# Gated recurrent scan with residual: single-slot hidden state, double-buffered output, rolled TensorE step loop, input projections gathered at block ends, and a new gate order

A Trainium2 kernel in raw Bass, reviewed for correctness before it was run.

## The reference

~~~python
import numpy as np
import jax
import jax.numpy as jnp
def _softmax(x, axis=-1):
    return jax.nn.softmax(x, axis=axis)
def _gelu(x):
    return jax.nn.gelu(x, approximate=True)
def _silu(x):
    return jax.nn.silu(x)
def _sigmoid(x):
    return jax.nn.sigmoid(x)
def _layernorm(x, axis=-1, eps=1e-05):
    m = jnp.mean(x, axis=axis, keepdims=True)
    v = jnp.var(x, axis=axis, keepdims=True)
    return (x - m) / jnp.sqrt(v + eps)
def _scatter_add(tgt, idx, src, axis=0):
    return tgt.at[idx].add(src)
def _segment_sum(src, seg, n):
    return jax.ops.segment_sum(src, seg, n)
kernel_name = 'mk_cond_resid_d1_seqx_r2_0a40cd'
def setup_inputs(seed: int=0):
    np.random.seed(seed)
    _w = jnp.asarray
    def _rec_inputs():
        import jax
        import jax.numpy as jnp
        _rk = jax.random.key(seed)
        x = -0.000125 + 0.9999 * jax.random.normal(jax.random.fold_in(_rk, 1), (8, 512, 512), jnp.float32)
        _lenS = 512 - jax.random.randint(jax.random.fold_in(_rk, 7), (8,), 0, max(1, 512 // 4) + 1, jnp.int32)
        _lenS2 = 512 - jax.random.randint(jax.random.fold_in(_rk, 8), (8,), 0, max(1, 512 // 4) + 1, jnp.int32)
        cond_1024 = -0.00493535 + 1.00056 * jax.random.normal(jax.random.fold_in(_rk, 11), (8, 512), jnp.float32)
        return (x, cond_1024)
    x, cond_1024 = _rec_inputs()
    def _L0_cond_setup():
        import jax, jax.numpy as jnp
        import numpy as np
        INPUT_DIM = 512
        LATENT_DIM = 512
        key = jax.random.key(seed)
        ks = jax.random.split(key, 8)
        B, T = (64, 256)
        concat_dim = INPUT_DIM + LATENT_DIM
        s = lambda fan_in: 1.0 / np.sqrt(fan_in)
        return {'x': jax.random.normal(ks[0], (B, T, INPUT_DIM), dtype=jnp.float32), 'h0': jax.random.normal(ks[1], (B, LATENT_DIM), dtype=jnp.float32), 'w_W': jax.random.uniform(ks[2], (concat_dim, 2 * LATENT_DIM), jnp.float32, -s(concat_dim), s(concat_dim)), 'w_b': jax.random.uniform(ks[3], (2 * LATENT_DIM,), jnp.float32, -s(concat_dim), s(concat_dim)), 'wx_W': jax.random.uniform(ks[4], (INPUT_DIM, LATENT_DIM), jnp.float32, -s(INPUT_DIM), s(INPUT_DIM)), 'wx_b': jax.random.uniform(ks[5], (LATENT_DIM,), jnp.float32, -s(INPUT_DIM), s(INPUT_DIM)), 'wh_W': jax.random.uniform(ks[6], (LATENT_DIM, LATENT_DIM), jnp.float32, -s(LATENT_DIM), s(LATENT_DIM)), 'wh_b': jax.random.uniform(ks[7], (LATENT_DIM,), jnp.float32, -s(LATENT_DIM), s(LATENT_DIM))}
    _L0_cond_all = _L0_cond_setup()
    _L0_cond_in = {k: v for k, v in _L0_cond_all.items() if k in ('w_W', 'w_b', 'wx_W', 'wx_b', 'wh_W', 'wh_b')}
    del _L0_cond_all
    return {'x': x, 'cond_1024': cond_1024, 'L0_cond_w_W': _L0_cond_in['w_W'], 'L0_cond_w_b': _L0_cond_in['w_b'], 'L0_cond_wx_W': _L0_cond_in['wx_W'], 'L0_cond_wx_b': _L0_cond_in['wx_b'], 'L0_cond_wh_W': _L0_cond_in['wh_W'], 'L0_cond_wh_b': _L0_cond_in['wh_b']}
def reference(x, cond_1024, L0_cond_w_W, L0_cond_w_b, L0_cond_wx_W, L0_cond_wx_b, L0_cond_wh_W, L0_cond_wh_b):
    import jax
    import jax.numpy as jnp
    def _L0_cond_ref(x, h0, w_W, w_b, wx_W, wx_b, wh_W, wh_b):
        import jax, jax.numpy as jnp
        import numpy as np
        INPUT_DIM = 512
        LATENT_DIM = 512
        xT = jnp.swapaxes(x, 0, 1)
        def step(h, x_t):
            fused = jax.nn.sigmoid(jnp.concatenate([x_t, h], axis=-1) @ w_W + w_b)
            hidden_state, output_state = jnp.split(fused, 2, axis=-1)
            memory_state = x_t @ wx_W + wx_b + hidden_state * (h @ wh_W + wh_b)
            h_new = output_state * h + (1.0 - output_state) * jnp.tanh(memory_state)
            return (h_new, h_new)
        _, hs = jax.lax.scan(step, h0, xT)
        return jnp.swapaxes(hs, 0, 1)
    x = x + _L0_cond_ref(x, cond_1024, L0_cond_w_W, L0_cond_w_b, L0_cond_wx_W, L0_cond_wx_b, L0_cond_wh_W, L0_cond_wh_b)
    return x
_drawn_inputs = setup_inputs
def setup_inputs(seed=0):
    import zlib
    import numpy as np
    out = dict(_drawn_inputs(seed))
    spreads = {}
    factors = {'L0_cond_w_b': 25.789, 'L0_cond_wx_b': 2.765, 'L0_cond_wh_b': 5.617}
    for name, (base, spread) in spreads.items():
        noise = np.random.default_rng([zlib.crc32(name.encode()), seed]).standard_normal(out[name].shape)
        drawn = base * np.exp(spread * noise) if base else spread * noise
        out[name] = jnp.asarray(drawn.astype(out[name].dtype))
    for name, factor in factors.items():
        out[name] = (out[name] * factor).astype(out[name].dtype)
    return out
~~~

## The kernel before

This version passed the check below.

~~~python
import concourse.bass as bass
from concourse import mybir
from contextlib import ExitStack
F32 = mybir.dt.float32
BF16 = mybir.dt.bfloat16
ALU = mybir.AluOpType
ACT = mybir.ActivationFunctionType
AX = mybir.AxisListType
P = 128
Q = 32
def build(nc, x, h0, w_W, w_b, wx_W, wx_b, wh_W, wh_b, out):
    KC, T, B = x.shape[1], x.shape[2], x.shape[3]
    D = KC * P
    GATES = 3
    R, Z, M = range(GATES)
    N = GATES * D
    PARTS = 3
    HALVES = 2
    HC = KC // HALVES
    HB = HC * B
    STEPS = 16
    BLOCKS = T // STEPS
    TOK = STEPS * B
    SLOTS = PARTS + 1
    UNITS = GATES * KC
    Y_HALF = STEPS // 2
    x_list = [(u, k) for u in range(UNITS) for k in range(KC)]
    X_PER_STEP = len(x_list) // STEPS
    X_PLAN = [x_list[X_PER_STEP * s:X_PER_STEP * (s + 1)] for s in range(STEPS)]
    X_ENDS = [[u for u, k in plan if k == KC - 1] for plan in X_PLAN]
    assert X_ENDS[STEPS - 1] == [UNITS - 1]
    ctx = ExitStack()
    with ctx:
        def sb(name, shape, dt):
            return ctx.enter_context(nc.sbuf_tensor(name, shape, dt))
        def sem(name):
            return ctx.enter_context(nc.semaphore(name))
        def halves(name):
            return [sem(f"{name}{o}") for o in range(HALVES)]
        x_sb = sb("x_sb", [P, KC, T * B + B], F32)
        wx = sb("wx", [P, KC, N], F32)
        wh_rest = sb("wh_rest", [P, KC, N], F32)
        wh = sb("wh", [P, PARTS, KC, N], BF16)
        bias_x = sb("bias_x", [P, UNITS], F32)
        bias_h = sb("bias_h", [P, KC], F32)
        xg = sb("xg", [P, 2, STEPS, GATES, HALVES, HB], F32)
        xg_0 = sb("xg_0", [P, 1, 1, GATES, HALVES, HB], F32)
        h = sb("h", [P, PARTS, STEPS, KC, B], F32)
        y = sb("y", [P, KC, STEPS, B], F32)
        pre = sb("pre", [P, HALVES, 2, HB], F32)
        r_gate = sb("r_gate", [P, HALVES, HB], F32)
        z_gate = sb("z_gate", [P, HALVES, HB], F32)
        one_minus_z = sb("one_minus_z", [P, HALVES, HB], F32)
        zh = sb("zh", [P, HALVES, HB], F32)
        m_terms = sb("m_terms", [P, HALVES, HC, SLOTS + 1, B], F32)
        m_pre = sb("m_pre", [P, HALVES, HB], F32)
        n_tanh = sb("n_tanh", [P, HALVES, HB], F32)
        zn = sb("zn", [P, HALVES, HB], F32)
        ps = ctx.enter_context(nc.psum_tensor("ps", [P, 8, 512], F32))
        X_BANK = GATES * HALVES
        def bank(o, g):
            return GATES * o + g
        def slots(o, g):
            return ps[:, bank(o, g), 0:HC * SLOTS * B].rearrange("p (c s b) -> p c s b", c=HC, s=SLOTS)
        h_bf = h[:, :, :, :, :].bitcast(BF16)
        def h_half(part, s, o):
            return h[:, part, s, HC * o:HC * (o + 1), :]
        def h_half_top(part, s, o):
            return h_bf[:, part, s, HC * o:HC * (o + 1), 1::2]
        def cb(ap):
            return ap.rearrange("p (c b) -> p c b", c=HC)
        bias_loaded = sem("bias_loaded")
        h0_loaded = sem("h0_loaded")
        wh_loaded = [sem(f"wh_loaded{k}") for k in range(KC)]
        wx_loaded = sem("wx_loaded")
        x_loaded = sem("x_loaded")
        y_stored = sem("y_stored")
        first_cut = [sem(f"first_cut{k}") for k in range(KC)]
        next_cut = [sem(f"next_cut{k}") for k in range(KC)]
        rest_left = [sem(f"rest_left{k}") for k in range(KC)]
        start_rest = sem("start_rest")
        product = [[sem(f"product{o}{g}") for g in range(GATES)] for o in range(HALVES)]
        x_product = sem("x_product")
        pre_ready = [[sem(f"pre_ready{o}{g}") for g in (R, Z)] for o in range(HALVES)]
        m_scaled = halves("m_scaled")
        m_pre_ready = halves("m_pre_ready")
        zn_ready = halves("zn_ready")
        h_written = halves("h_written")
        rest1_written = halves("rest1_written")
        h_ready = halves("h_ready")
        r_ready = halves("r_ready")
        z_ready = halves("z_ready")
        omz_ready = halves("omz_ready")
        tanh_ready = halves("tanh_ready")
        refilled = halves("refilled")
        cm_placed = sem("cm_placed")
        xg_ready = sem("xg_ready")
        xg_0_ready = sem("xg_0_ready")
        x_padded = sem("x_padded")
        zh_ready = halves("zh_ready")
        xm_placed = halves("xm_placed")
        y_early = sem("y_early")
        y_late = sem("y_late")
        block = ctx.enter_context(nc.Block())
        def held(eng, value):
            return value if isinstance(value, int) else eng.snap(value)
        @block.sync
        def _(sp):
            sp.sem_inc(y_stored, 16)
            sp.dma_start(h[:, 0, STEPS - 1, :, :], h0).then_inc(h0_loaded, 16)
            sp.dma_start(bias_x[:, 0:2 * KC], w_b).then_inc(bias_loaded, 16)
            sp.dma_start(bias_x[:, 2 * KC:3 * KC], wx_b).then_inc(bias_loaded, 16)
            sp.dma_start(bias_h[:, :], wh_b).then_inc(bias_loaded, 16)
            x_flat = x.rearrange("p c t b -> p c (t b)")
            out_flat = out.rearrange("p c t b -> p c (t b)")
            for i in range(2):
                sp.dma_start(x_sb[:, :, i * TOK:(i + 1) * TOK], x_flat[:, :, i * TOK:(i + 1) * TOK])\
                    .then_inc(x_loaded, 16)
            def load_wh(k):
                sp.dma_start(wh_rest[:, k, 0:2 * D], w_W[D + k * P:D + (k + 1) * P, :]).then_inc(wh_loaded[k], 16)
                sp.dma_start(wh_rest[:, k, 2 * D:N], wh_W[k * P:(k + 1) * P, :]).then_inc(wh_loaded[k], 16)
            for k in range(KC // 2):
                load_wh(k)
            for k in range(KC):
                sp.dma_start(wx[:, k, 0:2 * D], w_W[k * P:(k + 1) * P, :]).then_inc(wx_loaded, 16)
                sp.dma_start(wx[:, k, 2 * D:N], wx_W[k * P:(k + 1) * P, :]).then_inc(wx_loaded, 16)
            for k in range(KC // 2, KC):
                load_wh(k)
            with sp.Fori(2, BLOCKS) as i:
                sp.wait_ge(x_loaded, sp.snap(i * 16))
                cols = bass.ds(sp.snap(i * TOK), TOK)
                sp.dma_start(x_sb[:, :, cols], x_flat[:, :, cols]).then_inc(x_loaded, 16)
            sp.wait_ge(x_loaded, BLOCKS * 16)
            sp.sem_inc(x_loaded, 16)
            with sp.Fori(0, BLOCKS) as i:
                done = sp.snap(i + 2)
                sp.wait_ge(y_early, done)
                sp.wait_ge(y_late, done)
                sp.dma_start(out_flat[:, :, bass.ds(sp.snap(i * TOK), TOK)],
                             y[:, :, :, :].rearrange("p c t b -> p c (t b)")).then_inc(y_stored, 16)
            sp.wait_ge(y_stored, 16 * (BLOCKS + 1))
        @block.tensor
        def _(pe):
            def x_products(plan, i_next, unit0):
                for u, k in plan:
                    g, c = divmod(u, KC)
                    if k == 0 and not (isinstance(unit0, int) and unit0 + u < 2):
                        pe.wait_ge(xg_ready, unit0 + (u - 1))
                    first = isinstance(i_next, int)
                    cols = slice(0, B + TOK) if first else bass.ds(i_next * TOK + B, TOK)
                    mm = pe.matmul(ps[:, X_BANK + u % 2, 0 if first else B:B + TOK],
                                   wx[:, k, g * D + c * P:g * D + (c + 1) * P], x_sb[:, k, cols],
                                   start=(k == 0), stop=(k == KC - 1))
                    if k == KC - 1:
                        mm.then_inc(x_product, 1)
            def products(o, g, chunks, ks, s):
                for ci in chunks:
                    col = g * D + (HC * o + ci) * P
                    for k in ks:
                        for part in range(PARTS):
                            for q in range(0, P, Q):
                                mm = pe.matmul(ps[q:q + Q, bank(o, g), ci * SLOTS * B:(ci * SLOTS + PARTS) * B],
                                               wh[:, part, k, col + q:col + q + Q],
                                               h_bf[:, :, s - 1 if s else STEPS - 1, k, 1::2],
                                               start=(ci == 0 and k == 0 and part == 0),
                                               stop=(ci == HC - 1 and k == KC - 1 and part == PARTS - 1),
                                               skip_group_check=True, tile_position=(0, q))
                return mm
            ALL, FIRST, SECOND = range(HC), range(HC), range(HC, KC)
            def step(t0, s):
                nxt = held(pe, t0 + (s + 1))
                pe.wait_ge(h_ready[0], nxt)
                pe.wait_ge(refilled[0], nxt)
                products(0, R, ALL, FIRST, s)
                products(0, Z, ALL, FIRST, s)
                products(0, M, ALL, FIRST, s)
                pe.wait_ge(refilled[1], nxt)
                products(1, R, ALL, FIRST, s)
                products(1, Z, range(1), FIRST, s)
                pe.wait_ge(h_ready[1], nxt)
                for g in range(GATES):
                    products(0, g, ALL, SECOND, s).then_inc(product[0][g], 1)
                products(1, Z, range(1, HC), FIRST, s)
                products(1, M, ALL, FIRST, s)
                for g in range(GATES):
                    products(1, g, ALL, SECOND, s).then_inc(product[1][g], 1)
            pe.wait_ge(x_loaded, 2 * 16)
            pe.wait_ge(x_padded, 1)
            pe.wait_ge(wx_loaded, 2 * KC * 16)
            x_products(x_list, 0, 0)
            for k in range(KC):
                pe.wait_ge(first_cut[k], 1)
                pe.wait_ge(next_cut[k], PARTS - 1)
            pe.wait_ge(cm_placed, 1)
            with nc.Fori(0, BLOCKS - 1, engines=(mybir.EngineType.PE,), hint_back_edge=True) as i:
                t0 = pe.snap(i * STEPS)
                nxt_block = pe.snap(i + 1)
                unit0 = pe.snap(i * UNITS + UNITS)
                pe.wait_ge(x_loaded, pe.snap(t0 + 3 * 16))
                for s in range(STEPS):
                    step(t0, s)
                    x_products(X_PLAN[s], nxt_block, unit0)
            for s in range(STEPS):
                step(STEPS * (BLOCKS - 1), s)
        @block.scalar
        def _(act):
            def refill(o, addends):
                src = addends[:, :, R:Z + 1, o, :].rearrange("p a g (c b) -> p (a g) c b", c=HC)
                dst = ps[:, bank(o, R):bank(o, Z) + 1, 0:HC * SLOTS * B] \
                    .rearrange("p g (c s b) -> p g c s b", c=HC, s=SLOTS)[:, :, :, PARTS, :]
                act.activation(dst, src, ACT.Copy).then_inc(refilled[o], 1)
            def empty_0(u):
                g, c = divmod(u, KC)
                o, ci = divmod(c, HC)
                act.wait_ge(x_product, u + 1)
                act.activation(xg_0[:, 0, 0, g, o, ci * B:(ci + 1) * B], ps[:, X_BANK + u % 2, 0:B],
                               ACT.Identity, bias=bias_x[:, u:u + 1]).then_inc(xg_0_ready, 1)
            def empty(u, which, unit0):
                g, c = divmod(u, KC)
                o, ci = divmod(c, HC)
                act.wait_ge(x_product, unit0 + (u + 1))
                act.wait_ge(bias_loaded, 3 * 16)
                dst = xg[:, which, :, g, o, ci * B:(ci + 1) * B].rearrange("p a t b -> p (a t) b")
                act.activation(dst, ps[:, X_BANK + u % 2, B:B + TOK].rearrange("p (t b) -> p t b", b=B),
                               ACT.Identity, bias=bias_x[:, u:u + 1]).then_inc(xg_ready, 1)
            def step(t0, s, this, other, unit0, last):
                nxt = held(act, t0 + (s + 1))
                if s == 0:
                    empty(UNITS - 1, this, unit0 - UNITS)
                elif not last:
                    for u in X_ENDS[s - 1]:
                        empty(u, other, unit0)
                for o in range(HALVES):
                    act.wait_ge(pre_ready[o][R], nxt)
                    act.activation(r_gate[:, o, :], pre[:, o, R, :], ACT.Sigmoid).then_inc(r_ready[o], 1)
                    act.wait_ge(pre_ready[o][Z], nxt)
                    act.activation(z_gate[:, o, :], pre[:, o, Z, :], ACT.Sigmoid).then_inc(z_ready[o], 1)
                    act.activation(one_minus_z[:, o, :], pre[:, o, Z, :], ACT.Sigmoid, scale=-1.0)\
                        .then_inc(omz_ready[o], 1)
                    if s == 0 and o == 0:
                        act.wait_ge(xg_ready, unit0)
                    act.wait_ge(m_pre_ready[o], nxt)
                    act.activation(n_tanh[:, o, :], m_pre[:, o, :], ACT.Tanh).then_inc(tanh_ready[o], 1)
                    if not (last and s == STEPS - 1):
                        refill(o, xg[:, this, s])
            act.wait_ge(bias_loaded, 3 * 16)
            act.activation(n_tanh[:, 0, 0:KC], bias_h[:, :], ACT.Sigmoid)
            for o in range(HALVES):
                cm = bias_h[:, HC * o:HC * (o + 1)].unsqueeze(2).to_broadcast([P, HC, B])
                last_cm = act.activation(slots(o, M)[:, :, PARTS, :], cm, ACT.Copy)
            last_cm.then_inc(cm_placed, 1)
            def cut_part(part, k):
                act.wait_ge(rest_left[k], part)
                act.activation(wh[:, part, k, :], wh_rest[:, k, :], ACT.Copy).then_inc(next_cut[k], 1)
            for part, k in ((1, 0), (1, 1), (2, 0), (2, 1)):
                cut_part(part, k)
            cuts = {5: [(1, 2)], 8: [(1, 3), (2, 2)], 10: [(2, 3)]}
            for u in range(UNITS):
                empty_0(u)
                if u < UNITS - 1:
                    empty(u, slice(0, 1), 0)
                for part, k in cuts.get(u, []):
                    cut_part(part, k)
            act.wait_ge(xg_0_ready, UNITS)
            for o in range(HALVES):
                refill(o, xg_0[:, :, 0])
            with nc.Fori(0, BLOCKS - 1, engines=(mybir.EngineType.Activation,), hint_back_edge=True) as i:
                t0 = act.snap(i * STEPS)
                this = bass.ds(act.snap(i % 2), 1)
                other = bass.ds(act.snap((i + 1) % 2), 1)
                unit0 = act.snap(i * UNITS + UNITS)
                for s in range(STEPS):
                    step(t0, s, this, other, unit0, False)
            final = slice((BLOCKS - 1) % 2, (BLOCKS - 1) % 2 + 1)
            for s in range(STEPS):
                step(STEPS * (BLOCKS - 1), s, final, None, UNITS * BLOCKS, True)
        @block.vector
        def _(dve):
            def gate_sum(o, g, nxt):
                dve.wait_ge(product[o][g], nxt)
                dve.tensor_reduce(cb(pre[:, o, g, :]), slots(o, g).rearrange("p c s b -> p c b s"),
                                  AX.X, ALU.add).then_inc(pre_ready[o][g], 1)
            def m_scale(o, nxt):
                dve.wait_ge(product[o][M], nxt)
                dve.wait_ge(r_ready[o], nxt)
                r = cb(r_gate[:, o, :]).unsqueeze(2).to_broadcast([P, HC, SLOTS, B])
                dve.tensor_tensor(m_terms[:, o, :, 0:SLOTS, :], slots(o, M), r, ALU.mult).then_inc(m_scaled[o], 1)
            def m_sum(o, nxt):
                dve.wait_ge(m_scaled[o], nxt)
                dve.wait_ge(xm_placed[o], nxt)
                dve.tensor_reduce(cb(m_pre[:, o, :]), m_terms[:, o, :, :, :].rearrange("p c s b -> p c b s"),
                                  AX.X, ALU.add).then_inc(m_pre_ready[o], 1)
            def scale_n(o, nxt):
                dve.wait_ge(omz_ready[o], nxt)
                dve.wait_ge(tanh_ready[o], nxt)
                dve.tensor_tensor(zn[:, o, :], one_minus_z[:, o, :], n_tanh[:, o, :], ALU.mult)\
                    .then_inc(zn_ready[o], 1)
            def write_h(o, s, nxt):
                dve.wait_ge(zn_ready[o], nxt)
                dve.wait_ge(zh_ready[o], nxt)
                dve.tensor_tensor(h_half(0, s, o), cb(zn[:, o, :]), cb(zh[:, o, :]), ALU.add)\
                    .then_inc(h_written[o], 1)
            def write_rest1(o, s, nxt):
                dve.wait_ge(h_written[o], nxt)
                dve.tensor_tensor(h_half(1, s, o), h_half(0, s, o), h_half_top(0, s, o), ALU.subtract)\
                    .then_inc(rest1_written[o], 1)
            def write_rest2(o, s, nxt):
                dve.wait_ge(rest1_written[o], nxt)
                dve.tensor_tensor(h_half(2, s, o), h_half(1, s, o), h_half_top(1, s, o), ALU.subtract)\
                    .then_inc(h_ready[o], 1)
            def step(t0, i, s):
                nxt = held(dve, t0 + (s + 1))
                if s == 0:
                    dve.wait_ge(y_early, held(dve, i + 1))
                if s == Y_HALF:
                    dve.wait_ge(y_late, held(dve, i + 1))
                gate_sum(0, R, nxt)
                gate_sum(0, Z, nxt)
                m_scale(0, nxt)
                m_sum(0, nxt)
                gate_sum(1, R, nxt)
                scale_n(0, nxt)
                write_h(0, s, nxt)
                gate_sum(1, Z, nxt)
                write_rest1(0, s, nxt)
                m_scale(1, nxt)
                write_rest2(0, s, nxt)
                m_sum(1, nxt)
                scale_n(1, nxt)
                write_h(1, s, nxt)
                write_rest1(1, s, nxt)
                write_rest2(1, s, nxt)
            S = STEPS - 1
            dve.wait_ge(h0_loaded, 16)
            for o in range(HALVES):
                dve.tensor_tensor(h_half(1, S, o), h_half(0, S, o), h_half_top(0, S, o), ALU.subtract)\
                    .then_inc(start_rest, 1)
            for o in range(HALVES):
                dve.wait_ge(start_rest, o + 1)
                dve.tensor_tensor(h_half(2, S, o), h_half(1, S, o), h_half_top(1, S, o), ALU.subtract)\
                    .then_inc(h_ready[o], 1)
            def take_off(part, k):
                dve.tensor_tensor(wh_rest[:, k, :], wh_rest[:, k, :], wh[:, part, k, :], ALU.subtract)\
                    .then_inc(rest_left[k], 1)
            for k in range(KC):
                dve.wait_ge(wh_loaded[k], 2 * 16)
                dve.tensor_copy(wh[:, 0, k, :], wh_rest[:, k, :]).then_inc(first_cut[k], 1)
                dve.wait_ge(first_cut[k], 1)
                take_off(0, k)
                if k % 2:
                    for k1 in (k - 1, k):
                        dve.wait_ge(next_cut[k1], 1)
                        take_off(1, k1)
            with nc.Fori(0, BLOCKS - 1, engines=(mybir.EngineType.DVE,), hint_back_edge=True) as i:
                t0 = dve.snap(i * STEPS)
                for s in range(STEPS):
                    step(t0, i, s)
            for s in range(STEPS):
                step(STEPS * (BLOCKS - 1), BLOCKS - 1, s)
        @block.gpsimd
        def _(pool):
            def place_xm(o, addends):
                pool.tensor_copy(m_terms[:, o, :, SLOTS, :],
                                 addends[:, :, M, o, :].rearrange("p a (c b) -> p (a c) b", c=HC))\
                    .then_inc(xm_placed[o], 1)
            def add_x(s0, base, early_or_late):
                cols = base + s0 * B
                xs = x_sb[:, :, cols:cols + Y_HALF * B] if isinstance(cols, int) else \
                    x_sb[:, :, bass.ds(cols, Y_HALF * B)]
                pool.tensor_tensor(y[:, :, s0:s0 + Y_HALF, :],
                                   xs.rearrange("p c (t b) -> p c t b", b=B),
                                   h[:, 0, s0:s0 + Y_HALF, :, :].rearrange("p t c b -> p c t b"), ALU.add)\
                    .then_inc(early_or_late, 1)
            def step(t0, s, this, unit0, last):
                nxt = held(pool, t0 + (s + 1))
                for o in range(HALVES):
                    if s == 0 and o == 0:
                        pool.wait_ge(xg_ready, unit0)
                    pool.wait_ge(z_ready[o], nxt)
                    pool.tensor_tensor(cb(zh[:, o, :]), cb(z_gate[:, o, :]), h_half(0, s - 1 if s else STEPS - 1, o),
                                       ALU.mult).then_inc(zh_ready[o], 1)
                    if not (last and s == STEPS - 1):
                        pool.wait_ge(m_pre_ready[o], nxt)
                        pool.wait_ge(xg_0_ready, UNITS)
                        place_xm(o, xg[:, this, s])
                if s % Y_HALF == Y_HALF - 1:
                    pool.wait_ge(h_written[0], nxt)
                    pool.wait_ge(h_written[1], nxt)
                    if s == Y_HALF - 1:
                        pool.wait_ge(y_stored, held(pool, t0 + 16))
                    pool.wait_ge(x_loaded, 16)
                    add_x(s + 1 - Y_HALF, t0 * B, y_early if s < Y_HALF else y_late)
            pool.memset(x_sb[:, :, T * B:T * B + B], 0.0).then_inc(x_padded, 1)
            pool.sem_inc(y_early, 1)
            pool.sem_inc(y_late, 1)
            pool.wait_ge(xg_0_ready, UNITS)
            for o in range(HALVES):
                place_xm(o, xg_0[:, :, 0])
            with nc.Fori(0, BLOCKS - 1, engines=(mybir.EngineType.Pool,), hint_back_edge=True) as i:
                t0 = pool.snap(i * STEPS)
                this = bass.ds(pool.snap(i % 2), 1)
                unit0 = pool.snap(i * UNITS + UNITS)
                for s in range(STEPS):
                    step(t0, s, this, unit0, False)
            final = slice((BLOCKS - 1) % 2, (BLOCKS - 1) % 2 + 1)
            for s in range(STEPS):
                step(STEPS * (BLOCKS - 1), s, final, UNITS * BLOCKS, True)
def kernel(x, cond_1024, L0_cond_w_W, L0_cond_w_b, L0_cond_wx_W, L0_cond_wx_b, L0_cond_wh_W, L0_cond_wh_b):
    import numpy as np
    import concourse.bacc as bacc
    from concourse.bass_utils import run_bass_kernel_spmd
    x, cond = np.asarray(x), np.asarray(cond_1024)
    B, T, D = x.shape
    KC = D // P
    def columns(v):
        return np.ascontiguousarray(np.asarray(v).reshape(-1, P).transpose(1, 0))
    arrays = {
        "x": np.ascontiguousarray(x.reshape(B, T, KC, P).transpose(3, 2, 1, 0)),
        "h0": np.ascontiguousarray(cond.reshape(B, KC, P).transpose(2, 1, 0)),
        "w_W": np.ascontiguousarray(L0_cond_w_W),
        "w_b": columns(L0_cond_w_b),
        "wx_W": np.ascontiguousarray(L0_cond_wx_W),
        "wx_b": columns(L0_cond_wx_b),
        "wh_W": np.ascontiguousarray(L0_cond_wh_W),
        "wh_b": columns(L0_cond_wh_b),
    }
    nc = bacc.Bacc("TRN2", target_bir_lowering=False, num_devices=1)
    args = {n: nc.dram_tensor(f"in_{n}", a.shape, F32, kind="ExternalInput").ap() for n, a in arrays.items()}
    out = nc.dram_tensor("out_h", (P, KC, T, B), F32, kind="ExternalOutput").ap()
    build(nc, out=out, **args)
    r = run_bass_kernel_spmd(nc, [{f"in_{n}": a for n, a in arrays.items()}], core_ids=[0])
    got = r.results[0]["out_h"]
    return np.ascontiguousarray(got.transpose(3, 2, 1, 0).reshape(B, T, D))
~~~

## The change

The hidden state shrinks from one slot per step in a block to a single slot that is overwritten every step, and a new `h_read` semaphore tells VectorE when TensorE has finished with the first half. The residual add on GpSimd now runs once per step into a two-block `y`, so that one block is stored while the next is filled. TensorE runs its step as a rolled inner loop, and the next block's input projections are computed and emptied in one group after a block's sixteen steps. Gates go in the order R, M, Z so that the reset-scaled memory term starts earlier.

~~~diff
--- before.py
+++ after.py
@@ -22,14 +22,9 @@
     BLOCKS = T // STEPS
     TOK = STEPS * B
     SLOTS = PARTS + 1
     UNITS = GATES * KC
-    Y_HALF = STEPS // 2
     x_list = [(u, k) for u in range(UNITS) for k in range(KC)]
-    X_PER_STEP = len(x_list) // STEPS
-    X_PLAN = [x_list[X_PER_STEP * s:X_PER_STEP * (s + 1)] for s in range(STEPS)]
-    X_ENDS = [[u for u, k in plan if k == KC - 1] for plan in X_PLAN]
-    assert X_ENDS[STEPS - 1] == [UNITS - 1]
     ctx = ExitStack()
     with ctx:
         def sb(name, shape, dt):
             return ctx.enter_context(nc.sbuf_tensor(name, shape, dt))
@@ -44,10 +39,10 @@
         bias_x = sb("bias_x", [P, UNITS], F32)
         bias_h = sb("bias_h", [P, KC], F32)
         xg = sb("xg", [P, 2, STEPS, GATES, HALVES, HB], F32)
         xg_0 = sb("xg_0", [P, 1, 1, GATES, HALVES, HB], F32)
-        h = sb("h", [P, PARTS, STEPS, KC, B], F32)
-        y = sb("y", [P, KC, STEPS, B], F32)
+        h = sb("h", [P, PARTS, KC, B], F32)
+        y = sb("y", [P, 2, KC, STEPS, B], F32)
         pre = sb("pre", [P, HALVES, 2, HB], F32)
         r_gate = sb("r_gate", [P, HALVES, HB], F32)
         z_gate = sb("z_gate", [P, HALVES, HB], F32)
         one_minus_z = sb("one_minus_z", [P, HALVES, HB], F32)
@@ -61,13 +56,13 @@
         def bank(o, g):
             return GATES * o + g
         def slots(o, g):
             return ps[:, bank(o, g), 0:HC * SLOTS * B].rearrange("p (c s b) -> p c s b", c=HC, s=SLOTS)
-        h_bf = h[:, :, :, :, :].bitcast(BF16)
-        def h_half(part, s, o):
-            return h[:, part, s, HC * o:HC * (o + 1), :]
-        def h_half_top(part, s, o):
-            return h_bf[:, part, s, HC * o:HC * (o + 1), 1::2]
+        h_bf = h[:, :, :, :].bitcast(BF16)
+        def h_half(part, o):
+            return h[:, part, HC * o:HC * (o + 1), :]
+        def h_half_top(part, o):
+            return h_bf[:, part, HC * o:HC * (o + 1), 1::2]
         def cb(ap):
             return ap.rearrange("p (c b) -> p c b", c=HC)
         bias_loaded = sem("bias_loaded")
         h0_loaded = sem("h0_loaded")
@@ -98,17 +93,17 @@
         xg_0_ready = sem("xg_0_ready")
         x_padded = sem("x_padded")
         zh_ready = halves("zh_ready")
         xm_placed = halves("xm_placed")
-        y_early = sem("y_early")
-        y_late = sem("y_late")
+        y_added = sem("y_added")
+        h_read = halves("h_read")
         block = ctx.enter_context(nc.Block())
         def held(eng, value):
             return value if isinstance(value, int) else eng.snap(value)
         @block.sync
         def _(sp):
-            sp.sem_inc(y_stored, 16)
-            sp.dma_start(h[:, 0, STEPS - 1, :, :], h0).then_inc(h0_loaded, 16)
+            sp.sem_inc(y_stored, 2 * 16)
+            sp.dma_start(h[:, 0, :, :], h0).then_inc(h0_loaded, 16)
             sp.dma_start(bias_x[:, 0:2 * KC], w_b).then_inc(bias_loaded, 16)
             sp.dma_start(bias_x[:, 2 * KC:3 * KC], wx_b).then_inc(bias_loaded, 16)
             sp.dma_start(bias_h[:, :], wh_b).then_inc(bias_loaded, 16)
             x_flat = x.rearrange("p c t b -> p c (t b)")
@@ -132,14 +127,13 @@
                 sp.dma_start(x_sb[:, :, cols], x_flat[:, :, cols]).then_inc(x_loaded, 16)
             sp.wait_ge(x_loaded, BLOCKS * 16)
             sp.sem_inc(x_loaded, 16)
             with sp.Fori(0, BLOCKS) as i:
-                done = sp.snap(i + 2)
-                sp.wait_ge(y_early, done)
-                sp.wait_ge(y_late, done)
+                sp.wait_ge(y_stored, sp.snap(i * 16 + 2 * 16))
+                sp.wait_ge(y_added, sp.snap(i * STEPS + STEPS))
                 sp.dma_start(out_flat[:, :, bass.ds(sp.snap(i * TOK), TOK)],
-                             y[:, :, :, :].rearrange("p c t b -> p c (t b)")).then_inc(y_stored, 16)
-            sp.wait_ge(y_stored, 16 * (BLOCKS + 1))
+                             y[:, bass.ds(sp.snap(i % 2), 1)].rearrange("p a c t b -> p (a c) (t b)")).then_inc(y_stored, 16)
+            sp.wait_ge(y_stored, 16 * (BLOCKS + 2))
         @block.tensor
         def _(pe):
             def x_products(plan, i_next, unit0):
                 for u, k in plan:
@@ -152,39 +146,37 @@
                                    wx[:, k, g * D + c * P:g * D + (c + 1) * P], x_sb[:, k, cols],
                                    start=(k == 0), stop=(k == KC - 1))
                     if k == KC - 1:
                         mm.then_inc(x_product, 1)
-            def products(o, g, chunks, ks, s):
-                for ci in chunks:
+            def products(o, g, ks):
+                for ci in range(HC):
                     col = g * D + (HC * o + ci) * P
                     for k in ks:
                         for part in range(PARTS):
                             for q in range(0, P, Q):
                                 mm = pe.matmul(ps[q:q + Q, bank(o, g), ci * SLOTS * B:(ci * SLOTS + PARTS) * B],
-                                               wh[:, part, k, col + q:col + q + Q],
-                                               h_bf[:, :, s - 1 if s else STEPS - 1, k, 1::2],
+                                               wh[:, part, k, col + q:col + q + Q], h_bf[:, :, k, 1::2],
                                                start=(ci == 0 and k == 0 and part == 0),
                                                stop=(ci == HC - 1 and k == KC - 1 and part == PARTS - 1),
                                                skip_group_check=True, tile_position=(0, q))
                 return mm
-            ALL, FIRST, SECOND = range(HC), range(HC), range(HC, KC)
-            def step(t0, s):
-                nxt = held(pe, t0 + (s + 1))
+            FIRST, SECOND = range(HC), range(HC, KC)
+            def step(nxt):
+                pe.wait_ge(refilled[0], nxt)
                 pe.wait_ge(h_ready[0], nxt)
-                pe.wait_ge(refilled[0], nxt)
-                products(0, R, ALL, FIRST, s)
-                products(0, Z, ALL, FIRST, s)
-                products(0, M, ALL, FIRST, s)
+                for g in (R, M, Z):
+                    products(0, g, FIRST)
                 pe.wait_ge(refilled[1], nxt)
-                products(1, R, ALL, FIRST, s)
-                products(1, Z, range(1), FIRST, s)
                 pe.wait_ge(h_ready[1], nxt)
-                for g in range(GATES):
-                    products(0, g, ALL, SECOND, s).then_inc(product[0][g], 1)
-                products(1, Z, range(1, HC), FIRST, s)
-                products(1, M, ALL, FIRST, s)
-                for g in range(GATES):
-                    products(1, g, ALL, SECOND, s).then_inc(product[1][g], 1)
+                products(0, R, SECOND).then_inc(product[0][R], 1)
+                products(0, M, SECOND).then_inc(product[0][M], 1)
+                products(0, Z, SECOND).then_inc(product[0][Z], 1)
+                products(1, R, FIRST)
+                products(1, R, SECOND).then_inc(product[1][R], 1)
+                products(1, M, FIRST)
+                products(1, Z, FIRST).then_inc(h_read[0], 1)
+                products(1, M, SECOND).then_inc(product[1][M], 1)
+                products(1, Z, SECOND).then_inc(product[1][Z], 1)
             pe.wait_ge(x_loaded, 2 * 16)
             pe.wait_ge(x_padded, 1)
             pe.wait_ge(wx_loaded, 2 * KC * 16)
             x_products(x_list, 0, 0)
@@ -195,14 +187,14 @@
             with nc.Fori(0, BLOCKS - 1, engines=(mybir.EngineType.PE,), hint_back_edge=True) as i:
                 t0 = pe.snap(i * STEPS)
                 nxt_block = pe.snap(i + 1)
                 unit0 = pe.snap(i * UNITS + UNITS)
+                with nc.Fori(0, STEPS, engines=(mybir.EngineType.PE,), hint_back_edge=True) as j:
+                    step(pe.snap(t0 + j + 1))
                 pe.wait_ge(x_loaded, pe.snap(t0 + 3 * 16))
-                for s in range(STEPS):
-                    step(t0, s)
-                    x_products(X_PLAN[s], nxt_block, unit0)
-            for s in range(STEPS):
-                step(STEPS * (BLOCKS - 1), s)
+                x_products(x_list, nxt_block, unit0)
+            with nc.Fori(STEPS * (BLOCKS - 1), STEPS * BLOCKS, engines=(mybir.EngineType.PE,), hint_back_edge=True) as t:
+                step(pe.snap(t + 1))
         @block.scalar
         def _(act):
             def refill(o, addends):
                 src = addends[:, :, R:Z + 1, o, :].rearrange("p a g (c b) -> p (a g) c b", c=HC)
@@ -224,26 +216,31 @@
                 act.activation(dst, ps[:, X_BANK + u % 2, B:B + TOK].rearrange("p (t b) -> p t b", b=B),
                                ACT.Identity, bias=bias_x[:, u:u + 1]).then_inc(xg_ready, 1)
             def step(t0, s, this, other, unit0, last):
                 nxt = held(act, t0 + (s + 1))
-                if s == 0:
-                    empty(UNITS - 1, this, unit0 - UNITS)
-                elif not last:
-                    for u in X_ENDS[s - 1]:
-                        empty(u, other, unit0)
-                for o in range(HALVES):
+                def reset(o):
                     act.wait_ge(pre_ready[o][R], nxt)
                     act.activation(r_gate[:, o, :], pre[:, o, R, :], ACT.Sigmoid).then_inc(r_ready[o], 1)
+                def update(o):
                     act.wait_ge(pre_ready[o][Z], nxt)
                     act.activation(z_gate[:, o, :], pre[:, o, Z, :], ACT.Sigmoid).then_inc(z_ready[o], 1)
                     act.activation(one_minus_z[:, o, :], pre[:, o, Z, :], ACT.Sigmoid, scale=-1.0)\
                         .then_inc(omz_ready[o], 1)
-                    if s == 0 and o == 0:
-                        act.wait_ge(xg_ready, unit0)
+                def new(o):
                     act.wait_ge(m_pre_ready[o], nxt)
                     act.activation(n_tanh[:, o, :], m_pre[:, o, :], ACT.Tanh).then_inc(tanh_ready[o], 1)
-                    if not (last and s == STEPS - 1):
-                        refill(o, xg[:, this, s])
+                reset(0)
+                update(0)
+                if s == 0:
+                    act.wait_ge(xg_ready, unit0)
+                new(0)
+                reset(1)
+                if not (last and s == STEPS - 1):
+                    refill(0, xg[:, this, s])
+                update(1)
+                new(1)
+                if not (last and s == STEPS - 1):
+                    refill(1, xg[:, this, s])
             act.wait_ge(bias_loaded, 3 * 16)
             act.activation(n_tanh[:, 0, 0:KC], bias_h[:, :], ACT.Sigmoid)
             for o in range(HALVES):
                 cm = bias_h[:, HC * o:HC * (o + 1)].unsqueeze(2).to_broadcast([P, HC, B])
@@ -256,10 +253,9 @@
                 cut_part(part, k)
             cuts = {5: [(1, 2)], 8: [(1, 3), (2, 2)], 10: [(2, 3)]}
             for u in range(UNITS):
                 empty_0(u)
-                if u < UNITS - 1:
-                    empty(u, slice(0, 1), 0)
+                empty(u, slice(0, 1), 0)
                 for part, k in cuts.get(u, []):
                     cut_part(part, k)
             act.wait_ge(xg_0_ready, UNITS)
             for o in range(HALVES):
@@ -270,8 +266,10 @@
                 other = bass.ds(act.snap((i + 1) % 2), 1)
                 unit0 = act.snap(i * UNITS + UNITS)
                 for s in range(STEPS):
                     step(t0, s, this, other, unit0, False)
+                for u in range(UNITS):
+                    empty(u, other, unit0)
             final = slice((BLOCKS - 1) % 2, (BLOCKS - 1) % 2 + 1)
             for s in range(STEPS):
                 step(STEPS * (BLOCKS - 1), s, final, None, UNITS * BLOCKS, True)
         @block.vector
@@ -295,50 +293,46 @@
                 dve.wait_ge(tanh_ready[o], nxt)
                 dve.tensor_tensor(zn[:, o, :], one_minus_z[:, o, :], n_tanh[:, o, :], ALU.mult)\
                     .then_inc(zn_ready[o], 1)
             def write_h(o, s, nxt):
+                dve.wait_ge(h_read[0] if o == 0 else product[1][Z], nxt)
+                dve.wait_ge(zh_ready[o], nxt)
                 dve.wait_ge(zn_ready[o], nxt)
-                dve.wait_ge(zh_ready[o], nxt)
-                dve.tensor_tensor(h_half(0, s, o), cb(zn[:, o, :]), cb(zh[:, o, :]), ALU.add)\
+                dve.tensor_tensor(h_half(0, o), cb(zn[:, o, :]), cb(zh[:, o, :]), ALU.add)\
                     .then_inc(h_written[o], 1)
             def write_rest1(o, s, nxt):
                 dve.wait_ge(h_written[o], nxt)
-                dve.tensor_tensor(h_half(1, s, o), h_half(0, s, o), h_half_top(0, s, o), ALU.subtract)\
+                dve.tensor_tensor(h_half(1, o), h_half(0, o), h_half_top(0, o), ALU.subtract)\
                     .then_inc(rest1_written[o], 1)
             def write_rest2(o, s, nxt):
                 dve.wait_ge(rest1_written[o], nxt)
-                dve.tensor_tensor(h_half(2, s, o), h_half(1, s, o), h_half_top(1, s, o), ALU.subtract)\
+                dve.tensor_tensor(h_half(2, o), h_half(1, o), h_half_top(1, o), ALU.subtract)\
                     .then_inc(h_ready[o], 1)
             def step(t0, i, s):
                 nxt = held(dve, t0 + (s + 1))
-                if s == 0:
-                    dve.wait_ge(y_early, held(dve, i + 1))
-                if s == Y_HALF:
-                    dve.wait_ge(y_late, held(dve, i + 1))
                 gate_sum(0, R, nxt)
+                m_scale(0, nxt)
                 gate_sum(0, Z, nxt)
-                m_scale(0, nxt)
                 m_sum(0, nxt)
                 gate_sum(1, R, nxt)
                 scale_n(0, nxt)
                 write_h(0, s, nxt)
-                gate_sum(1, Z, nxt)
                 write_rest1(0, s, nxt)
                 m_scale(1, nxt)
                 write_rest2(0, s, nxt)
+                gate_sum(1, Z, nxt)
                 m_sum(1, nxt)
                 scale_n(1, nxt)
                 write_h(1, s, nxt)
                 write_rest1(1, s, nxt)
                 write_rest2(1, s, nxt)
-            S = STEPS - 1
             dve.wait_ge(h0_loaded, 16)
             for o in range(HALVES):
-                dve.tensor_tensor(h_half(1, S, o), h_half(0, S, o), h_half_top(0, S, o), ALU.subtract)\
+                dve.tensor_tensor(h_half(1, o), h_half(0, o), h_half_top(0, o), ALU.subtract)\
                     .then_inc(start_rest, 1)
             for o in range(HALVES):
                 dve.wait_ge(start_rest, o + 1)
-                dve.tensor_tensor(h_half(2, S, o), h_half(1, S, o), h_half_top(1, S, o), ALU.subtract)\
+                dve.tensor_tensor(h_half(2, o), h_half(1, o), h_half_top(1, o), ALU.subtract)\
                     .then_inc(h_ready[o], 1)
             def take_off(part, k):
                 dve.tensor_tensor(wh_rest[:, k, :], wh_rest[:, k, :], wh[:, part, k, :], ALU.subtract)\
                     .then_inc(rest_left[k], 1)
@@ -362,38 +356,32 @@
             def place_xm(o, addends):
                 pool.tensor_copy(m_terms[:, o, :, SLOTS, :],
                                  addends[:, :, M, o, :].rearrange("p a (c b) -> p (a c) b", c=HC))\
                     .then_inc(xm_placed[o], 1)
-            def add_x(s0, base, early_or_late):
-                cols = base + s0 * B
-                xs = x_sb[:, :, cols:cols + Y_HALF * B] if isinstance(cols, int) else \
-                    x_sb[:, :, bass.ds(cols, Y_HALF * B)]
-                pool.tensor_tensor(y[:, :, s0:s0 + Y_HALF, :],
-                                   xs.rearrange("p c (t b) -> p c t b", b=B),
-                                   h[:, 0, s0:s0 + Y_HALF, :, :].rearrange("p t c b -> p c t b"), ALU.add)\
-                    .then_inc(early_or_late, 1)
+            def add_x(t0, s, which):
+                cols = (t0 + s) * B
+                xs = x_sb[:, :, cols:cols + B] if isinstance(cols, int) else x_sb[:, :, bass.ds(pool.snap(cols), B)]
+                pool.tensor_tensor(y[:, which, :, s, :].rearrange("p a c b -> p (a c) b"), xs, h[:, 0, :, :], ALU.add)\
+                    .then_inc(y_added, 1)
             def step(t0, s, this, unit0, last):
                 nxt = held(pool, t0 + (s + 1))
                 for o in range(HALVES):
                     if s == 0 and o == 0:
                         pool.wait_ge(xg_ready, unit0)
                     pool.wait_ge(z_ready[o], nxt)
-                    pool.tensor_tensor(cb(zh[:, o, :]), cb(z_gate[:, o, :]), h_half(0, s - 1 if s else STEPS - 1, o),
+                    pool.tensor_tensor(cb(zh[:, o, :]), cb(z_gate[:, o, :]), h_half(0, o),
                                        ALU.mult).then_inc(zh_ready[o], 1)
                     if not (last and s == STEPS - 1):
                         pool.wait_ge(m_pre_ready[o], nxt)
                         pool.wait_ge(xg_0_ready, UNITS)
                         place_xm(o, xg[:, this, s])
-                if s % Y_HALF == Y_HALF - 1:
-                    pool.wait_ge(h_written[0], nxt)
-                    pool.wait_ge(h_written[1], nxt)
-                    if s == Y_HALF - 1:
-                        pool.wait_ge(y_stored, held(pool, t0 + 16))
-                    pool.wait_ge(x_loaded, 16)
-                    add_x(s + 1 - Y_HALF, t0 * B, y_early if s < Y_HALF else y_late)
+                if s == 0:
+                    pool.wait_ge(y_stored, held(pool, t0 + 16))
+                    pool.wait_ge(x_loaded, held(pool, t0 + 16))
+                pool.wait_ge(h_written[0], nxt)
+                pool.wait_ge(h_written[1], nxt)
+                add_x(t0, s, this)
             pool.memset(x_sb[:, :, T * B:T * B + B], 0.0).then_inc(x_padded, 1)
-            pool.sem_inc(y_early, 1)
-            pool.sem_inc(y_late, 1)
             pool.wait_ge(xg_0_ready, UNITS)
             for o in range(HALVES):
                 place_xm(o, xg_0[:, :, 0])
             with nc.Fori(0, BLOCKS - 1, engines=(mybir.EngineType.Pool,), hint_back_edge=True) as i:
~~~

## The check

The check is the build for the chip, then a run in the instruction-level simulator with its race detector on. The run must end, and the outputs must be finite and agree with the reference within bounds. The ways it can end:

A. it passes
B. a data race: two accesses to the same memory (SBUF, PSUM or DRAM) that nothing orders, a PSUM bank conflict among them
C. a semaphore race: a wait that different increments can meet, or an increment or clear that is not ordered with a wait and can change what the wait sees
D. deadlock or hang: instructions wait on each other for ever, whether the build finds the cycle, the simulator stops, or the run times out
E. NaN or inf turns up in an output or on the way
F. wrong values: finite, but they differ from the reference by more than the check allows
G. a read of memory that was never written or still holds another tile's data, or an access out of bounds
H. the build refuses the kernel: no space, an operand or instruction that the hardware rules do not allow, or a check of the builder such as low-precision accumulation
I. the chip stops the program with an error

## The review, before the run

Sizes: B=8, KC=4, STEPS=16, BLOCKS=32, UNITS=12, HC=2.

**Single-slot `h` (most exposed).** VectorE writes it. TensorE, GpSimd `zh` and GpSimd `add_x` read it.
- Half 0 against TensorE: every FIRST product (k=0,1) of both output halves is issued no later than `products(1, Z, FIRST).then_inc(h_read[0], 1)`. Only SECOND products (k=2,3) follow. `write_h(0)` waits on `h_read[0]`.
- Half 1 against TensorE: `write_h(1)` waits on `product[1][Z]`, the step's last matmul.
- Parts 1 and 2 are written after `write_h` on VectorE, so the same waits cover them.
- `zh` reads the old half, and `write_h` waits on `zh_ready[o]`.
- `add_x(s)` reads both halves. `write_h(0, s+1)` has no wait on `y_added`; it is ordered only because `zh(0, s+1)` follows `add_x(s)` on GpSimd and increments `zh_ready[0]`. This place deserves the least trust. By the Trainium skill's GPSIMD reference, an instruction completes only when all eight cores are done, and each core takes instructions in order, so the later increment covers the earlier read. The passing version relied on the same pattern on ScalarE: `empty_0(u)` reads a bank that TensorE reuses after only `empty(u)`'s increment.
- New values: `add_x` waits for both `h_written`; TensorE waits for `h_ready[o]`, which starts at 1 from the prologue.

**`y` and stores.**
- `y_stored` starts at 32. Block i on GpSimd waits for 16(i+1), which is 32+16(i-1), so store i-2 is done; that store used the same half.
- Store i-1 is issued only after the SP engine has seen that same value, so partial increments of two stores cannot mix.
- `y_added` reaches 16(i+1) after block i, matching `i * STEPS + STEPS`.
- The final wait is 16·34 = 32+32·16.

**Input projections.**
- The prologue empties all 12 units, so `xg_ready` is 12, which is `unit0` at i=0. The total is 12+31·12 = 384 = `UNITS * BLOCKS`.
- Bank reuse for unit u waits for `unit0 + (u - 1)`, so unit u-2 has been emptied.
- TensorE waits for x_loaded ≥ 16(i+3), covering columns up to (i+2)·TOK+B. At i=30 this is 528, supplied by the extra `sem_inc`, and `x_padded` covers the tail.
- GpSimd's `t0 + 16` wait is already implied by TensorE's earlier waits, including at block 0, where two loads share the semaphore.
- ScalarE writes the other `xg` half at block end; its last GpSimd reader was ordered through `xm_placed` in step 0.

**PSUM.**
- `refill(0)` writes banks 0 and 1 after both half-0 gate sums; TensorE is then in banks 3–5. `refill(1)` writes banks 3 and 4 after `pre_ready[1][Z]`, and TensorE waits for `refilled[1]` before its next half-1 product.
- Bank 2 and bank 5 reuse is ordered by `h_ready`, which follows `m_scale`.
- As the Trainium skill's PSUM page states, a start clears the written bits of the bank in that quadrant. The start still falls on ci=0, k=0, part=0 and precedes chunk 1. Slot 3 is never a matmul output, so its addend survives.

**Deadlock.**
- VectorE's early `m_scale(0)` needs `reset(0)`, which needs only `gate_sum(0,R)`.
- `write_h(0)` needs `h_read[0]`, and TensorE has no wait left in the step at that point.
- ScalarE's `reset(1)` needs `gate_sum(1,R)`, issued before `scale_n(0)`. `update(1)` needs `gate_sum(1,Z)`, issued before `scale_n(1)`.
- Besides the x loads, block-end x products need only ScalarE emptying, which comes after its own step 15.
- Stores begin after all loads, and loads do not wait for compute.

**Build and shapes.**
- SBUF is near 170 KB per partition and there are 66 semaphores.
- The `(a c)` merges have a=1. The nested `Fori` with `t0 + j + 1` and two register-addressed operands in `add_x` are new but ordinary.

**Numerics.** The summation order within each bank is unchanged, and `y` is the same fp32 add.

Chances: A 84%, B 6%, C 2%, D 2%, E 0.5%, F 2%, G 0.5%, H 2.5%, I 0.5%.
Forecast: A.

## The result

The version passed the check.

## An earlier try

An earlier version of this change failed with a semaphore race:

~~~text
SemaphoreRace: Pool (I-3946) waits for semaphore $108 y_stored >= 48, which can be met by SP (I-116) (incremented it to 48) and also by SP (I-116) (incremented it to 64): on hardware the wait may pass after either.
~~~

From that version to this one:

~~~diff
--- before.py
+++ after.py
@@ -128,6 +128,7 @@
             sp.wait_ge(x_loaded, BLOCKS * 16)
             sp.sem_inc(x_loaded, 16)
             with sp.Fori(0, BLOCKS) as i:
+                sp.wait_ge(y_stored, sp.snap(i * 16 + 2 * 16))
                 sp.wait_ge(y_added, sp.snap(i * STEPS + STEPS))
                 sp.dma_start(out_flat[:, :, bass.ds(sp.snap(i * TOK), TOK)],
                              y[:, bass.ds(sp.snap(i % 2), 1)].rearrange("p a c t b -> p (a c) (t b)")).then_inc(y_stored, 16)
~~~

## Why

**The store count on `y_stored`.** This is the one place where an earlier run decides. `y` now has two halves, and GpSimd in block i waits for `y_stored` ≥ 16(i+1). SP starts the semaphore at 32 with `sp.sem_inc(y_stored, 2 * 16)`, so store 0 brings it to 48 and store 1 to 64. The reported value, 48, is therefore GpSimd's wait in block 2, before half 0 is filled again.

The earlier try lacked `sp.wait_ge(y_stored, sp.snap(i * 16 + 2 * 16))`. SP issued store 1 as soon as `y_added` reached 32, with store 0 possibly still in flight. The detector reported that the wait for 48 "can be met by" both increments. The Trainium skill's page "DMA: Bandwidth & Descriptors" gives the mechanism: up to 16 engines add to the semaphore as they finish, so early completions of a second transfer can fill the count of the first. GpSimd could then overwrite a half that store 0 is still reading.

With the line, store i waits for 32+16i, which means stores 0 to i-1 have landed. Store 1 is issued only after 48 has been seen, so only store 0 can produce 48. The two versions differ by this line alone, and this one passed.

The version before the change needed no such wait. It had one `y`, and GpSimd waited for store i-1 halfway through block i, before it could finish the block that releases store i. The second half removed that hidden serialisation.

**The single slot of `h`, half 0, against TensorE.** `write_h(0)` comes on VectorE after `gate_sum(1, R)`, so without a further wait it knows only that `product[1][R]` is done. `products(1, M, FIRST)` and `products(1, Z, FIRST)` still read chunks 0 and 1 after that. The wait on `h_read[0]`, incremented by `products(1, Z, FIRST).then_inc(h_read[0], 1)`, covers them. Leaving it out would leave those reads unordered with the write, and attaching the increment to `products(1, M, FIRST)` would leave the reads of `products(1, Z, FIRST)` unordered (not run).

**Half 1.** `write_h(1)` waits for `product[1][Z]`, the last matmul of the step. VectorE has already waited for it in `gate_sum(1, Z, nxt)`, so here the order of the VectorE code carries the safety as well.

**`h` against GpSimd.** `zh` reads the old state, and `write_h` waits for `zh_ready[o]`. `add_x` of step s reads the new state, and VectorE does not wait on `y_added` before the overwrite in step s+1. The order runs through GpSimd's own sequence: `add_x(t0, s, this)` ends the step, and the next `zh` increments `zh_ready[0]`. Moving `add_x` behind the next step's `zh` would remove it (not run).

**Projections gathered at the block end.** The prologue now empties all 12 units, so `xg_ready` is 12 when block 0 waits for `unit0` = 12, and 384 at the last block. Keeping the old `if u < UNITS - 1` would leave it at 11. ScalarE's wait in step 0 of block 0 would then come before the block-end `empty` calls that could raise it, and ScalarE would hang (not run).

**PSUM.** `refill(0)` follows `update(0)`, so both half-0 gate sums have finished reading banks 0 and 1. TensorE waits for `refilled[0]` before it writes banks 0 and 1 again. The same holds for `refill(1)` with banks 3 and 4.

**Not settled.** Only the missing `y_stored` wait was tried. The importance of every other line is read from the code. No timing is shown, so whether serialised stores or gathered projections cost or gain time is open.

## On a chip

A simulator pass leaves open whether, on a chip, a completed `zh` on GpSimd really implies that all eight cores have finished the reads of the preceding `add_x`. That rests on the GPSIMD page the review names, which says that completion needs all eight cores and that each core takes its share in turn; no chip run is shown.

## The review in hindsight

The forecast was right, and the review closed the place where the earlier try had failed. The deciding step is: "Store i-1 is issued only after the SP engine has seen that same value, so partial increments of two stores cannot mix." It put 16(i+1) on the GpSimd side beside the SP wait for store i-1, which is also 16i+16, and found them equal. That is the property the missing line had broken.

The count "so store i-2 is done; that store used the same half" is right too: 16(i+1) is 32 plus i-1 completed stores.

The place named as deserving the least trust was the overwrite of `h` after `add_x`. The review followed it to the `zh_ready[0]` increment that orders it, and supported this with a ScalarE precedent in the version that had passed. That precedent holds as far as the check goes: for units 0 to 9, whose bank is reused in the prologue, `empty_0(u)` has only the increment of the later `empty(u)` between it and TensorE's reuse of the bank.

No real flaw is visible. The `y_stored` wait proved to be the fragile line, though the review treated it as one of several routine counts.

## What to carry to other kernels

When a change adds a second buffer to an output, check whether the single buffer had been keeping two transfers from being in flight together on one semaphore. For each wait on a DMA semaphore, list every transfer that may be in flight at that moment; if a later one can add to the count, make the issuer wait for the earlier count first, or give each buffer its own semaphore and check that the buffer's next transfer cannot be issued before the wait for its last one has passed. When a state is reduced to one slot, list every reader of the old value and name the increment, on or after its last read, that the writer waits for.
